# A change to a kernel

A Trainium2 kernel in Tile for eight cores. Each change is traced through the code before it is run; then its result is given, and at the end why.

## The inputs

From the reference program:

~~~python
kernel_name = 'mk_adj_resnorm_d2_adj_r2_68d674'
_drawn_inputs = setup_float32
def setup_float32(seed: int=0):
    np.random.seed(seed)
    _w = jnp.asarray
    def _rec_inputs():
        import jax
        import jax.numpy as jnp
        _gk = jax.random.key(0)
        x = -0.000929 + 1 * jax.random.normal(jax.random.fold_in(_gk, 1), (8192, 64), jnp.float32)
        _a = jax.random.bernoulli(jax.random.fold_in(_gk, 2), 0.000488281, (8192, 8192))
        _a = jnp.logical_or(_a, jnp.swapaxes(_a, -1, -2))
        _a = jnp.logical_or(_a, jnp.eye(8192, dtype=bool))
        _af = _a.astype(jnp.float32)
        adj = _af
        return (x, adj)
    x, adj = _rec_inputs()
    def _L0_gnn_setup():
        import jax, jax.numpy as jnp
        import numpy as np
        N = 8192
        D_IN = 64
        D_OUT = 64
        EDGE_P = 0.002
        key = jax.random.key(0)
        kx, ka, kw = jax.random.split(key, 3)
        X = jax.random.normal(kx, (N, D_IN), dtype=jnp.float32)
        adj = (jax.random.uniform(ka, (N, N)) < EDGE_P).astype(jnp.float32)
        W = jax.random.normal(kw, (D_OUT, 2 * D_IN), dtype=jnp.float32) * (1.0 / np.sqrt(2 * D_IN))
        return {'X': X, 'adj': adj, 'W': W}
    _L0_gnn_all = _L0_gnn_setup()
    _L0_gnn_in = {k: v for k, v in _L0_gnn_all.items() if k in ('W',)}
    del _L0_gnn_all
    def _L1_gnn_setup():
        import jax, jax.numpy as jnp
        import numpy as np
        N = 8192
        IN_C = 64
        OUT_C = 64
        key = jax.random.key(0)
        k1, k2, k3 = jax.random.split(key, 3)
        x = jax.random.normal(k1, (N, IN_C), dtype=jnp.float32)
        adj = jax.random.uniform(k2, (N, N), dtype=jnp.float32)
        scale = jnp.sqrt(6.0 / (IN_C + OUT_C))
        weight = jax.random.uniform(k3, (IN_C, OUT_C), dtype=jnp.float32, minval=-scale, maxval=scale)
        return {'x': x, 'adj': adj, 'weight': weight}
    _L1_gnn_all = _L1_gnn_setup()
    _L1_gnn_in = {k: v for k, v in _L1_gnn_all.items() if k in ('weight',)}
    del _L1_gnn_all
    return {'x': x, 'adj': adj, 'L0_gnn_W': _L0_gnn_in['W'], 'L1_gnn_weight': _L1_gnn_in['weight']}
def setup_float32(seed=0):
    import zlib
    import numpy as np
    out = dict(_drawn_inputs(seed))
    spreads = {}
    factors = {}
    for name, (base, spread) in spreads.items():
        noise = np.random.default_rng([zlib.crc32(name.encode()), seed]).standard_normal(out[name].shape)
        drawn = base * np.exp(spread * noise) if base else spread * noise
        out[name] = jnp.asarray(drawn.astype(out[name].dtype))
    for name, factor in factors.items():
        out[name] = (out[name] * factor).astype(out[name].dtype)
    return out
def setup_inputs():
    return {k: jnp.asarray(v).astype(jnp.bfloat16) for k, v in setup_float32(0).items()}
~~~

## The kernel

This version passes the check below.

~~~python
from contextlib import ExitStack
from concourse import bass, mybir
from concourse.libnrt import PhysicalAddress
from concourse.masks import make_identity
from concourse.replica_groups import get_dma_mask_from_physical, logical_to_physical_core_id
BF = mybir.dt.bfloat16
F32 = mybir.dt.float32
ALU = mybir.AluOpType
ACTF = mybir.ActivationFunctionType
ET = mybir.EngineType
N, D, R = 8192, 64, 8
NT = 8
NCH = 64
EPS = 1e-5
GROUPS = [list(range(8))]
def input_shard_spec():
    return {}
def kernel(tc, ins, outs):
    nc = tc.nc
    x, adj, W, Wg = ins["x"], ins["adj"], ins["L0_gnn_W"], ins["L1_gnn_weight"]
    out = outs[0]
    pid = nc.gpsimd.partition_id()
    with ExitStack() as st:
        big = st.enter_context(tc.sbuf_pool(name="big", bufs=1))
        shr = st.enter_context(tc.sbuf_pool(name="shr", bufs=1))
        work = st.enter_context(tc.sbuf_pool(name="work", bufs=2))
        stage = st.enter_context(tc.sbuf_pool(name="stage", bufs=7))
        pT = st.enter_context(tc.psum_pool(name="pT", bufs=2))
        pL = st.enter_context(tc.psum_pool(name="pL", bufs=2))
        pM = st.enter_context(tc.psum_pool(name="pM", bufs=2))
        pA = st.enter_context(tc.psum_pool(name="pA", bufs=1))
        xs = shr.tile([128, R, NT * D], BF, name="xs", tag="s0")
        sT = shr.tile([128, R, 4, 128], BF, name="sT", tag="s1")
        wsb = big.tile([D, 2 * D], BF, name="wsb")
        wg = big.tile([D, D], BF, name="wg")
        at = [big.tile([128, 32, 128, 2], BF, name=f"at{t}") for t in range(NT)]
        ident = big.tile([128, 128], BF, name="ident")
        identf = big.tile([128, 128], F32, name="identf")
        ye = big.tile([128, NCH, 66], BF, name="ye")
        wt = big.tile([128, 2, 2 * D], BF, name="wt")
        wcc = big.tile([D, D], BF, name="wcc")
        xm = big.tile([128, NT, D], BF, name="xm")
        sx = big.tile([128, 4, 128], BF, name="sx")
        xw1 = big.tile([128, NT, D], F32, name="xw1")
        x1 = big.tile([128, NT, 2, D], BF, name="x1")
        zm = [big.tile([128, 1, D], BF, name=f"zm{t}") for t in range(NT)]
        ym = big.tile([128, NT, D], BF, name="ym")
        epst = big.tile([128, 1], F32, name="epst")
        with tc.manual_schedule(engines={ET.PE, ET.SP, ET.DVE, ET.Activation, ET.Pool}):
            xv = x[:, :].rearrange("(g r kp t) f -> g kp r (t f)", g=4, r=R, t=NT)
            for g in range(4):
                nc.sync.dma_start(out=xs[32 * g:32 * g + 32, :, :], in_=xv[g])
            pid_sp = nc.sync.partition_id()
            nc.vector.memset(epst[:], EPS)
            warm = work.tile([128, 1], F32, name="warm")
            nc.scalar.activation(warm[:], epst[:], ACTF.Sqrt)
            pieces = {}
            def rows_of(t, ib):
                rows = adj[bass.ds(pid_sp * 256 + 2048 * ib, 256), :]
                return rows.rearrange("(kp t) (g c) -> t g kp c", t=NT, g=4)[t]
            SPLIT = {t: ((0, 4), (4, 8)) for t in range(NT - 1)}
            SPLIT[NT - 1] = ((0, 4), (4, 6), (6, 8))
            def load(t):
                for h, (r0, r1) in enumerate(SPLIT[t]):
                    for ib in range(4):
                        w = (r1 - r0) * 256
                        s = stage.tile([128, w], BF, name=f"stg{w}", bufs=7 if w == 1024 else 8)
                        nc.sync.dma_start(out=s[:], in_=rows_of(t, ib)[:, :, r0 * 256:r1 * 256])
                        if (t, h, ib) == (0, 0, 1):
                            nc.sync.dma_start(out=wsb[:], in_=W[:, :])
                        if (t, h, ib) == (0, 1, 1):
                            nc.sync.dma_start(out=wg[:], in_=Wg[:, :])
                        pieces[t, h, ib] = s
            def flip(t, ib, h):
                s = pieces[t, h, ib]
                r0, r1 = SPLIT[t][h]
                nr = r1 - r0
                iv = s[:].bitcast(F32).rearrange("p (r k b) -> p r b k", r=nr, b=4)
                of = at[t][:, r0 * 4:r1 * 4, :, :].rearrange("p a i two -> p a (i two)").bitcast(F32)
                ov = of[:, :, ib * 32:(ib + 1) * 32].rearrange("p (r b) i -> p r b i", b=4)
                nc.vector.transpose(ov, iv)
            for t in range(NT):
                load(t)
            make_identity(nc, ident[:])
            nc.gpsimd.tensor_copy(identf[:], ident[:])
            nc.gpsimd.memset(ye[:, :, 64:66], 1.0)
            cen = work.tile([D, D], F32, name="cen")
            nc.vector.tensor_scalar(cen[:], ident[0:D, 0:D], 1.0 / D, None, op0=ALU.subtract)
            def xtr(r2):
                pt = pT.tile([128, 8, 128], BF, name="pt")
                for k in range(8):
                    nc.tensor.transpose(pt[:, k, :], xs[:, r2 * 2 + k // 4, (k % 4) * 128:(k % 4 + 1) * 128], ident[:])
                eng = nc.vector.tensor_copy if r2 in (1, 2) else nc.scalar.copy
                eng(sT[:, r2 * 2:r2 * 2 + 2, :, :].rearrange("p r q k -> p (r q) k"), pt[:])
            def ymm(r2):
                for r in range(2 * r2, 2 * r2 + 2):
                    py = pM.tile([128, 8, D], F32, name="pm")
                    for k in range(4):
                        nc.tensor.matmul(py[:, 2 * k:2 * k + 2, :], lhsT=sT[:, r, k, :], rhs=wt[:, 1, :], start=True, stop=True)
                    nc.scalar.copy(ye[:, r * 8:r * 8 + 8, 0:D], py[:])
            xtr(0)
            flip(0, 0, 0)
            nc.vector.memset(wt[:], 0.0)
            xtr(1)
            flip(0, 1, 0)
            pw3 = pM.tile([128, 2 * D], BF, name="pm")
            for h in range(2):
                for w in range(2):
                    nc.tensor.transpose(pw3[h * D:(h + 1) * D, w * D:(w + 1) * D], wsb[:, w * D:(w + 1) * D], ident[0:D, 0:D])
            for w in (1, 0):
                for h in range(2):
                    nc.vector.tensor_copy(wt[h * D:(h + 1) * D, w, h * D:(h + 1) * D], pw3[h * D:(h + 1) * D, w * D:(w + 1) * D])
            wf = work.tile([D, D], F32, name="wf")
            wtc = work.tile([D, D], F32, name="wtc")
            xtr(2)
            xtr(3)
            nc.scalar.copy(wf[:], wg[:])
            ymm(0)
            ymm(1)
            ymm(2)
            ymm(3)
            nc.gpsimd.tensor_copy(sx[:].rearrange("p q k -> p (q k)"),
                                  sT[:].rearrange("p r q k -> p r (q k)")[:, bass.ds(pid, 1), :].rearrange("p a k -> p (a k)"))
            nc.gpsimd.tensor_copy(xm[:].rearrange("p t f -> p (t f)"),
                                  xs[:, bass.ds(pid, 1), :].rearrange("p a k -> p (a k)"))
            def xw1_mm():
                py = pM.tile([128, 8, D], F32, name="pm")
                for k in range(4):
                    nc.tensor.matmul(py[:, 2 * k:2 * k + 2, :], lhsT=sx[:, k, :], rhs=wt[:, 0, :], start=True, stop=True)
                nc.scalar.copy(xw1[:], py[:])
            def wcc_a():
                pw = pM.tile([128, 128], F32, name="pm")
                nc.tensor.matmul(pw[0:D, 0:D], lhsT=wf[:], rhs=cen[:], start=True, stop=True)
                nc.scalar.copy(wtc[:], pw[0:D, 0:D])
            def wcc_b():
                pw2 = pM.tile([128, 128], F32, name="pm")
                nc.tensor.matmul(pw2[0:D, 0:D], lhsT=wtc[:], rhs=cen[:], start=True, stop=True)
                nc.scalar.copy(wcc[:], pw2[0:D, 0:D])
            zall = shr.tile([128, R, NT, D], BF, name="zall", tag="s0")
            yall = shr.tile([128, 2, R, 4 * D], BF, name="yall", tag="s1")
            nc.gpsimd.memset(yall[:], 0.0)
            def lhs(t, r, tau):
                return at[t][:, r * 4 + tau // 2, :, tau % 2]
            pas, us = {}, {}
            def l1(t, rs):
                if t not in pas:
                    pas[t] = pL.tile([128, 256], F32, name="pa")
                for r in rs:
                    for tau in range(NT):
                        nc.tensor.matmul(pas[t][:, 0:65], lhsT=lhs(t, r, tau), rhs=ye[:, r * 8 + tau, 0:65],
                                         start=(r == 0 and tau == 0), stop=(r == R - 1 and tau == NT - 1))
            def keep_warm(t, n):
                for _ in range(n):
                    nc.tensor.matmul(pas[t][:, 128:192], lhsT=ident[:], rhs=ident[:, 0:D], start=False, stop=False,
                                     skip_group_check=True)
            def postA(t, fast=False):
                pa = pas[t]
                deg = work.tile([128, 1], F32, name="deg")
                nc.vector.tensor_scalar(deg[:], pa[:, 64:65], 1.0, None, op0=ALU.max)
                nc.vector.reciprocal(deg[:], deg[:])
                h = work.tile([128, D], F32, name="h")
                nc.vector.scalar_tensor_tensor(h[:], pa[:, 0:D], deg[:], xw1[:, t, :], op0=ALU.mult, op1=ALU.add)
                u = work.tile([128, D], F32, name="u")
                rstd = work.tile([128, 1], F32, name="rstd")
                nc.vector.scalar_tensor_tensor(u[:], h[:], 0.0, xm[:, t, :], op0=ALU.max, op1=ALU.add)
                mv = work.tile([128, 2], F32, name="mv")
                if fast:
                    st6 = work.tile([128, 6], F32, name="st6")
                    nc.vector.bn_stats(st6[:], u[:])
                    nc.vector.bn_aggr(mv[:], st6[:])
                us[t] = (u, mv, rstd)
            def post_tr(t, fast=False):
                u, mv, rstd = us[t]
                pt = pM.tile([128, 128], F32, name="pm")
                nc.tensor.transpose(pt[0:D, :], u[:], identf[:])
                uT = work.tile([D, 128], BF, name="uT")
                if fast:
                    nc.scalar.copy(uT[:], pt[0:D, :])
                    nc.scalar.activation(rstd[:], mv[:, 1:2], ACTF.Sqrt, bias=epst[:], scale=1.0)
                else:
                    junk = work.tile([128, D], F32, name="junk")
                    nc.scalar.activation(junk[:], u[:], ACTF.Identity, scale=-1.0 / D, accum_out=mv[:, 0:1])
                    junk = work.tile([128, D], F32, name="junk")
                    nc.scalar.activation(junk[:], u[:], ACTF.Square, bias=mv[:, 0:1], accum_out=mv[:, 1:2])
                    nc.scalar.activation(rstd[:], mv[:, 1:2], ACTF.Sqrt, bias=epst[:], scale=1.0 / D)
                    nc.scalar.copy(uT[:], pt[0:D, :])
                us[t] += (uT,)
            def post_mm(t):
                u, mv, rstd, uT = us[t]
                pz = pM.tile([128, D], F32, name="pm")
                nc.tensor.matmul(pz[:], lhsT=uT[:], rhs=wcc[:], start=True, stop=True)
                us[t] += (pz,)
            def postB(t, fast=False):
                u, mv, rstd, uT, pz = us[t]
                nc.vector.reciprocal(rstd[:], rstd[:])
                if fast:
                    nc.vector.tensor_scalar(zm[t][:, 0, :], pz[:], rstd[:], None, op0=ALU.mult)
                else:
                    nc.scalar.activation(zm[t][:, 0, :], pz[:], ACTF.Copy, scale=rstd[:])
            def post_x1(t, fast=False):
                u, mv, rstd, uT, pz = us[t]
                x1f = work.tile([128, D], F32, name="x1f")
                nc.gpsimd.tensor_scalar(x1f[:], u[:], mv[:, 0:1], rstd[:],
                                        op0=ALU.subtract if fast else ALU.add, op1=ALU.mult)
                nc.gpsimd.tensor_copy(x1[:, t, 0, :], x1f[:])
                nc.gpsimd.tensor_tensor(x1[:, t, 1, :], x1f[:], x1[:, t, 0, :], op=ALU.subtract)
            acc = [pA.tile([128, 2, D], F32, name=f"acc{g}") for g in range(2)]
            acc += [pT.tile([128, 2, D], F32, name="pt") for g in range(2)]
            started = [False] * 4
            left = {(t, tau, r) for t in range(NT) for tau in range(NT) for r in range(R)}
            def l2(units):
                for t, tau, r in units:
                    left.remove((t, tau, r))
                    g = t // 2
                    done = not any(q[0] // 2 == g for q in left)
                    nc.tensor.matmul(acc[g][:, t % 2, :], lhsT=lhs(t, r, tau), rhs=zall[:, r, tau, :],
                                     start=not started[g], stop=done, skip_group_check=True)
                    started[g] = True
            def l2_x1(t):
                g = t // 2
                for k in range(2):
                    nc.tensor.matmul(acc[g][:, t % 2, :], lhsT=ident[:], rhs=x1[:, t, k, :], start=not started[g], stop=False,
                                     skip_group_check=True)
                    started[g] = True
            def avail(tmax, taumax):
                return sorted((q for q in left if q[0] <= tmax and q[1] <= taumax), key=lambda q: (q[1], q[0], q[2]))
            with tc.collective(replica_groups=GROUPS, shared_outs=[zall[:], yall[:]], sems=NT + 2) as cc:
                def send(dst, src, k):
                    inc = cc.remote_dma_broadcast_einops(dst, src, remote_sem=cc.sems[k], repeat="R p t f -> S p R t f")
                    cc.wait_inc(cc.sems[k], inc, acquire=[dst])
                def send_z(t):
                    send(zall[:, :, t:t + 1, :], zm[t][:], t)
                L = NT - 1
                flip(0, 2, 0)
                flip(0, 3, 0)
                l1(0, range(4))
                wcc_a()
                for ib in range(4):
                    flip(0, ib, 1)
                l1(0, range(4, 8))
                wcc_b()
                xw1_mm()
                for t in range(1, NT):
                    p = t - 1
                    l2(avail(p, p - 1)[:48 if t > 4 else 32])
                    flip(t, 0, 0)
                    flip(t, 1, 0)
                    if t < 4:
                        flip(t, 2, 0)
                        flip(t, 3, 0)
                    postA(p)
                    post_tr(p)
                    l2(avail(p, p - 1)[:16])
                    post_mm(p)
                    if t < 4:
                        flip(t, 0, 1)
                        flip(t, 1, 1)
                    else:
                        flip(t, 2, 0)
                        flip(t, 3, 0)
                    postB(p)
                    send_z(p)
                    post_x1(p)
                    l2(avail(p, p - 1))
                    l1(t, range(*SPLIT[t][0]))
                    if t < L:
                        keep_warm(t, 20)
                    if t >= 4:
                        flip(t, 0, 1)
                        flip(t, 1, 1)
                    flip(t, 2, 1)
                    flip(t, 3, 1)
                    l2_x1(p)
                    if t == L:
                        l1(t, range(*SPLIT[t][1]))
                        for ib in range(4):
                            flip(t, ib, 2)
                        l2(avail(p, p)[:14])
                    l1(t, range(*SPLIT[t][-1]))
                postA(L, True)
                fill = avail(L, L - 1)
                l2(fill[:37])
                post_tr(L, True)
                l2(fill[37:54])
                post_mm(L)
                postB(L, True)
                send_z(L)
                post_x1(L, True)
                l2(fill[54:])
                sq = work.tile([128, 6, D], F32, name="sq")
                st = work.tile([128, 2, 6], F32, name="st")
                var = [work.tile([128, 4, 2], F32, name=f"var{g}") for g in range(2)]
                rs = [work.tile([128, 4], F32, name=f"rs{g}") for g in range(2)]
                def squares(k):
                    for q in range(2):
                        nc.scalar.activation(sq[:, 2 * (k - k // 3) + q, :], acc[k][:, q, :], ACTF.Square, scale=D ** -0.5,
                                             accum_out=var[k // 2][:, 2 * (k % 2) + q, 1:2])
                def stats(k):
                    for q in range(2):
                        nc.vector.bn_stats(st[:, q, :], acc[k][:, q, :])
                    for q in range(2):
                        nc.vector.bn_aggr(var[k // 2][:, 2 * (k % 2) + q, :], st[:, q, :])
                def inv(g):
                    nc.scalar.activation(rs[g][:], var[g][:, :, 1], ACTF.Sqrt, bias=epst[:], scale=1.0)
                    nc.vector.reciprocal(rs[g][:], rs[g][:])
                def scale(k):
                    g, o = k // 2, 2 * (k % 2)
                    nc.vector.tensor_tensor(ym[:, 2 * k:2 * k + 2, :], acc[k][:],
                                            rs[g][:, o:o + 2].unsqueeze(2).to_broadcast([128, 2, D]), op=ALU.mult)
                def to_rank0(g):
                    for arm in tc.SwitchCoreId([ET.Pool], n=256):
                        rank = arm.logical % 8
                        root = logical_to_physical_core_id(arm.logical - rank, arm.node_id_4, trn_type="TRN2")
                        pa = PhysicalAddress.from_phys(root)
                        mask = get_dma_mask_from_physical(int(arm) % 128, root)
                        cc.remote_dma(yall[:, g, rank, :], ym[:, 4 * g:4 * g + 4, :].rearrange("p t f -> p (t f)"),
                                      remote_sem=cc.sems[NT + g], pid=pa.pnc, routing_id=pa.rid, dma_engine_mask=mask)
                        if rank == 0:
                            inc = 0
                            for q in range(8):
                                ps = logical_to_physical_core_id(arm.logical + q, arm.node_id_4, trn_type="TRN2")
                                inc += bin(get_dma_mask_from_physical(ps, root)).count("1")
                            cc.wait_inc(cc.sems[NT + g], inc, acquire=[yall[:, g]])
                l2(avail(1, L))
                squares(0)
                l2(avail(3, L))
                squares(1)
                inv(0)
                l2_x1(L)
                l2(avail(5, L))
                scale(0)
                scale(1)
                l2(avail(7, L))
                stats(2)
                squares(3)
                to_rank0(0)
                inv(1)
                scale(2)
                scale(3)
                to_rank0(1)
            ov = out[:, :].rearrange("(g r kp t) f -> g kp r (t f)", g=4, r=R, t=NT)
            for h in range(2):
                for g in range(4):
                    (nc.sync if g % 2 == 0 else nc.scalar).dma_start(
                        out=ov[g][:, :, h * 256:(h + 1) * 256],
                        in_=yall[32 * g:32 * g + 32, h, :, :])
~~~

## The check

Each version is built for the chip and then run in the instruction-level simulator with its race detector on. The run must end, and the outputs must be finite and agree with the reference within bounds. A version can fail by a data race, a semaphore race, a deadlock, NaN or inf, wrong values, a read of memory that it has not written, or a refusal by the build. The simulator fills memory that was never written with NaN and refuses most reads of bytes that still belong to an earlier tile. Tile gives a tile its slot at its first write; tiles of one tag take their slots in the order in which the code first writes them, while other ready work may be reordered; a deadlock over slots is found when the kernel is built.

## Change 1, to the kernel above

~~~diff
--- before.py
+++ after.py
@@ -118,11 +118,11 @@
             ymm(0)
             ymm(1)
             ymm(2)
-            ymm(3)
-            nc.gpsimd.tensor_copy(sx[:].rearrange("p q k -> p (q k)"),
-                                  sT[:].rearrange("p r q k -> p r (q k)")[:, bass.ds(pid, 1), :].rearrange("p a k -> p (a k)"))
-            nc.gpsimd.tensor_copy(xm[:].rearrange("p t f -> p (t f)"),
-                                  xs[:, bass.ds(pid, 1), :].rearrange("p a k -> p (a k)"))
+            def own_rows():
+                nc.gpsimd.tensor_copy(sx[:].rearrange("p q k -> p (q k)"),
+                                      sT[:].rearrange("p r q k -> p r (q k)")[:, bass.ds(pid, 1), :].rearrange("p a k -> p (a k)"))
+                nc.gpsimd.tensor_copy(xm[:].rearrange("p t f -> p (t f)"),
+                                      xs[:, bass.ds(pid, 1), :].rearrange("p a k -> p (a k)"))
             def xw1_mm():
                 py = pM.tile([128, 8, D], F32, name="pm")
                 for k in range(4):
@@ -138,7 +138,6 @@
                 nc.scalar.copy(wcc[:], pw2[0:D, 0:D])
             zall = shr.tile([128, R, NT, D], BF, name="zall", tag="s0")
             yall = shr.tile([128, 2, R, 4 * D], BF, name="yall", tag="s1")
-            nc.gpsimd.memset(yall[:], 0.0)
             def lhs(t, r, tau):
                 return at[t][:, r * 4 + tau // 2, :, tau % 2]
             pas, us = {}, {}
@@ -234,6 +233,9 @@
                 flip(0, 2, 0)
                 flip(0, 3, 0)
                 l1(0, range(4))
+                ymm(3)
+                own_rows()
+                nc.gpsimd.memset(yall[:], 0.0)
                 wcc_a()
                 for ib in range(4):
                     flip(0, ib, 1)
@@ -248,13 +250,17 @@
                     if t < 4:
                         flip(t, 2, 0)
                         flip(t, 3, 0)
+                    if t == 1:
+                        flip(t, 0, 1)
+                        flip(t, 1, 1)
                     postA(p)
                     post_tr(p)
                     l2(avail(p, p - 1)[:16])
                     post_mm(p)
                     if t < 4:
-                        flip(t, 0, 1)
-                        flip(t, 1, 1)
+                        if t > 1:
+                            flip(t, 0, 1)
+                            flip(t, 1, 1)
                     else:
                         flip(t, 2, 0)
                         flip(t, 3, 0)
~~~

### Trace

1. The diff, hunk by hunk.
 - Hunk 1: `ymm(3)` leaves the preamble. The two Pool copies into `sx` and `xm` become `own_rows()`. They read `sT` (tag s1) and `xs` (tag s0).
 - Hunk 2: `nc.gpsimd.memset(yall[:], 0.0)` leaves the preamble. `yall` has tag s1.
 - Hunk 3: inside `tc.collective(...)`, after `l1(0, range(4))`, come `ymm(3)`, `own_rows()` and the memset. They write PSUM tag `pm`, `ye`, `sx`, `xm` and `yall`.
 - Hunk 4: at t = 1, `flip(1,0,1)` and `flip(1,1,1)` move ahead of `postA(0)`. They touch `at[1]` and `stage` slots.
 - Hunk 5: the old place of those two flips now runs only for t = 2 and 3.

2. Does `l1(0, range(4))` read `ye` rows that nobody has written? It reads `ye[:, r * 8 + tau, 0:65]` for r = 0..3, so chunks 0 to 31. `ymm(r2)` writes chunks of r = 2·r2 and 2·r2+1, so `ymm(0)` and `ymm(1)` cover them. Column 64 comes from `nc.gpsimd.memset(ye[:, :, 64:66], 1.0)`, which did not move. `ymm(3)` writes r = 6 and 7, chunks 48 to 63, first read by `l1(0, range(4, 8))`, which is traced after it. Tile tracks that read after write.

3. Is the PSUM order of tag `pm` (two slots) disturbed? The order was `ymm(2)` r = 4, 5, `ymm(3)` r = 6, 7, then `wcc_a`, `wcc_b`, `xw1_mm`, and it remains so. The r = 6 tile takes the slot whose reader is the ScalarE copy of r = 4, issued earlier. Between them PE runs 32 accumulating matmuls into `pas[0]`, from pool `pL` and therefore in another bank. The `start=True` of `ymm(3)` clears bits in its own bank only, since the Trainium skill's PSUM page limits the zero region to the output's 2 KiB bank. The open group in `pas[0]` keeps its sums.

4. Are `sx` and `xm` ready in time? `xw1_mm` reads `sx` after `wcc_b()`, and `own_rows()` precedes `wcc_a()`. `xm` is first read in `postA(0)`, in trip t = 1. Both names are unchanged, and the Pool operands are SBUF, so they are legal.

5. Can the flips at t = 1 exhaust `stage`? The 1024-wide pieces use 7 slots. Pieces 0 to 3 are (0, half 0), 4 to 7 are (0, half 1), 8 to 11 are (1, half 0), and 12 and 13 are the moved ones. Piece 12 needs the slot of piece 5 and piece 13 that of piece 6, released by `flip(0,1,1)` and `flip(0,2,1)`, both earlier on DVE. The DVE order is now (1,0..3,0), (1,0,1), (1,1,1), `postA(0)`, `postB(0)`, (1,2,1), (1,3,1). The moved flips wait only for loads, so `postA(0)` is delayed but not blocked. At t = 2 the text order is the old one; at t = 7 the `else` branch is untouched. No piece is flipped twice: at t = 1 the inner `if t > 1` is false.

6. Could `memset(yall)` wipe data from a peer? Remote writes into `yall` come from `to_rank0`, which follows `l2` over every `z` in `zall`, rank 0's included. On rank 0 the memset precedes `post_x1(0)` on Pool. `l2_x1(0)` on PE waits for that later Pool result, and `l1(1, ...)`'s last part, `postA(1)` and `send_z(1)` follow. Peers therefore cannot finish their sums before rank 0's memset, provided that Pool completions are counted in order.

7. Does `memset(yall)` wait for something behind it? `yall` takes slot s1 from `sT`. The last readers of `sT` are `ymm(3)` on PE and the `sx` copy on Pool, both traced earlier. The `ymm(3)` matmuls need `wt`, `sT` and a `pm` slot, none of which waits on Pool's memset. By itself the memset finds its slot.

8. What of slot s0? `zall` succeeds `xs` there. In the passing code every read of `xs` stands before the line `with tc.collective(replica_groups=GROUPS, shared_outs=[zall[:], yall[:]], sems=NT + 2) as cc:`. The `xtr` reads still do. The read by `own_rows()`, `xs[:, bass.ds(pid, 1), :]`, now stands after the entry.
 `zall` is written by all eight cores' `send_z`, so a peer must learn that this core's s0 bytes are free before its first broadcast lands. `wait_inc(..., acquire=[dst])` orders the arrival with local readers; it tells no sender that the destination is free. The printed construct that names the destinations is the entry, through `shared_outs`. Issue order on this core's Pool queue says nothing about a faster peer.

9. Follow both possible places of that readiness signal.
 - At the entry: the signal must stand for owned bytes. `zall` needs s0, s0 needs the release of `xs`, and that release depends on all accessors of `xs`, the `xm` copy of `own_rows()` among them. `yall` likewise needs s1, whose release needs the `sx` copy. Both copies are Pool instructions traced after the entry. `tc.manual_schedule(engines={... ET.Pool})` names Pool, which carries the remote work (`SwitchCoreId([ET.Pool])`). If the entry's instruction is on Pool in traced order, it waits for a release that only later Pool instructions can give. That is a cycle over slots, which the build reports.
 - At the first send: `send_z(0)` comes after `own_rows()` and after `postA(0)`, which reads `xm`. The release of `xs` is then already reachable and nothing cycles.

10. Which of the two do the printed lines support? The code that emits the signal is left out. `shared_outs` is handed over at the entry, before any send, and for `zall` nothing else before a send could claim the slot. `shared_outs` also lists `yall`, which previously held its slot by then through the memset; the change removes that too. Against this, the check says that a slot is given at the first write, and a mere listing need not be a write. The signal might also sit on another engine or be allowed to drift later than `own_rows()`: on ScalarE, for example, it would wait for Pool copies that do not depend on it, without a cycle.

11. If the signal did not wait for `xs` at all, a peer's `z` could land over `xs` while `own_rows()` reads it, which would be a data race. Tile's tracking of slot releases makes the wait the more likely form, so this ranks below the cycle.

12. Weighing. The `ye` order, the PSUM slots, the stage slots and the flips close. One place stays open: the reads of `xs` and `sT` on Pool after the collective that hands their bytes to peers. If the entry claims its outputs, the build should meet a slot cycle before any simulation; if it claims them only at the first send, the version should run through. The first reading fits `shared_outs` somewhat better, so the forecast leans narrowly to a deadlock found at build time, with a race as the lesser alternative.

Verdict before the run: it deadlocks (chance of passing: 45 in 100).

### Result

The version deadlocked.

~~~text
concourse.bass_interp.DeadlockException: Deadlock detected!
Tile zall_399 (needed by I-406, InstRemoteDMABroadcastHostgenTriggerAnt from kernel.py::226) is waiting for a slot of tag 's0' of pool 'shr' (bufs=1); all of that tag's slots are held by xs_120.
Tile yall_400 (needed by I-406, InstRemoteDMABroadcastHostgenTriggerAnt from kernel.py::226) is waiting for a slot of tag 's1' of pool 'shr' (bufs=1); all of that tag's slots are held by sT_121.
Tile stg1024_206 (needed by I-207, InstDMACopy from kernel.py::68) is waiting for a slot of tag 'stg1024' (without tag= or offset=, a tile's tag is its name) of pool 'stage' (bufs=7); all of that tag's slots are held by stg1024_192, stg1024_194, stg1024_196, stg1024_198, stg1024_200, stg1024_202, stg1024_204.
If the tiles on a line above must be live at the same time, raise bufs= for their tag or give some of them another tag.
Core 0, ins I-209, InstDMACopy from kernel.py::68 deadlocked waiting for instruction I-207, InstDMACopy from kernel.py::68 to start in instruction I-209
Core 0, ins I-211, InstDMACopy from kernel.py::68 deadlocked waiting for instruction I-209, InstDMACopy from kernel.py::68 to start in instruction I-211
~~~

## Trying a fix

Step 9 found it: entry instruction I-406 waits for `xs_120` and `sT_121`, whose last readers, `ymm(3)` and `own_rows()`, are traced later; stalled `stg1024_206` likely follows. Here those readers are put before the entry; moving `l1(0, range(4))` there too keeps the intended order.

~~~diff
--- before.py
+++ after.py
@@ -224,4 +224,10 @@
             def avail(tmax, taumax):
                 return sorted((q for q in left if q[0] <= tmax and q[1] <= taumax), key=lambda q: (q[1], q[0], q[2]))
+            flip(0, 2, 0)
+            flip(0, 3, 0)
+            l1(0, range(4))
+            ymm(3)
+            own_rows()
+            nc.gpsimd.memset(yall[:], 0.0)
             with tc.collective(replica_groups=GROUPS, shared_outs=[zall[:], yall[:]], sems=NT + 2) as cc:
                 def send(dst, src, k):
@@ -231,10 +237,4 @@
                     send(zall[:, :, t:t + 1, :], zm[t][:], t)
                 L = NT - 1
-                flip(0, 2, 0)
-                flip(0, 3, 0)
-                l1(0, range(4))
-                ymm(3)
-                own_rows()
-                nc.gpsimd.memset(yall[:], 0.0)
                 wcc_a()
                 for ib in range(4):
~~~

Every reader of `xs` and `sT` now stands before the entry, so both slots can be released without a later Pool instruction, and `yall` is zeroed before peers may learn that it is free. The order of work on PE, DVE and the `pm` slots is unchanged. The moved lines need nothing from the collective. A second fault hidden by the deadlock, perhaps in the stage slots at t = 1, remains a small risk. Chance of passing: 93 in 100.

The patched version passed the check.

The run confirms that the entry can be ordered once `ymm(3)` and `own_rows()` are traced before it; it does not time the version, which was not run on a chip. The patch cures the fault and keeps the change's order of `l1(0, range(4))` before `ymm(3)`. It gives up an entry placed ahead of that work. The new place of the memset was not tested alone.

## Why change 1 failed

An instruction that claims a single-slot tag waits for every reader of the tile that holds it, so none of those readers may be held behind that instruction. The message and `bufs=1` of pool `shr` show the wait: the entry asks for slots for everything in `shared_outs`. What held the readers behind the entry is not printed; the likely link is the Pool order of step 9, since both copies are Pool instructions traced after the entry. Before the change, `ymm(3)` and both Pool copies preceded the entry, and `nc.gpsimd.memset(yall[:], 0.0)` had already taken s1.

On a chip. The build stops while the instructions are being ordered, so no program exists and nothing reaches a chip.

The trace in hindsight. The forecast was right. Steps 8 and 9 decided it, by placing the `own_rows()` reads after the entry and following the slot claim into a cycle. Step 1 miscounts the diff: it lists five hunks where four are printed, the last of which holds both edits to the flips.

Step 10 was a guess, said so, on the left-out code behind `tc.collective`; the result settles that the entry asks for `yall` as well as `zall`. Whether the entry's instruction sits on Pool remains likely only.

The race of step 11 was conditional, and the failing version never reached a run that could show it. In the patched version `own_rows()` is traced before the entry.

To carry over. When reads of a tile are moved past the entry of a collective, check whether a buffer in `shared_outs` shares that tile's single-slot tag: the entry here needs the slot, so no reader of the old tile may be held behind it. Tracing the last reader before the entry makes sure of that; a later reader closes a cycle only where it must wait for the entry, as it does behind it on the same engine in traced order.
